# A change to a kernel

A Trainium2 kernel in raw Bass. Each change is traced through the code before it is run; then its result is given, and at the end why.

## The inputs

From the reference program:

~~~python
kernel_name = 'mk_audio_tower_d1_tok_audfeat768_r4_c40f69'
~~~

The reference program's inputs, by name, type and shape:

~~~text
x: float32 [64, 256, 192]
L0_tok_Wq: float32 [8, 16]
L0_tok_bq: float32 [8]
L0_tok_Wkv: float32 [16, 16]
L0_tok_bkv: float32 [8]
L0_attn_Wq: float32 [192, 768]
L0_attn_Wk: float32 [192, 192]
L0_attn_Wv: float32 [192, 192]
L0_attn_Wo: float32 [768, 192]
L0_ffn_in_weight: float32 [768, 192]
L0_ffn_in_bias: float32 [768]
L0_ffn_out_weight: float32 [768, 192]
~~~

## The kernel

This version passes the check below.

~~~python
from contextlib import ExitStack
import numpy as np
import concourse.bass as bass
from concourse import mybir
ALU = mybir.AluOpType
ACT = mybir.ActivationFunctionType
F32 = mybir.dt.float32
F32R = mybir.dt.float32r
BF16 = mybir.dt.bfloat16
AX_X = mybir.AxisListType.X
P = 128
D = 192
D2 = D - P
DP = 2 * P
T = 16
T2 = T // 2
NH, NKV, HD = 12, 3, 64
REP = NH // NKV
DQ, DKV = NH * HD, NKV * HD
BANKW = 384
HALF = HD // 2
HID = 768
NM = HID // P
SCALE = float(np.float32((HD * 4 / 12) ** -0.5))
TOK_SCALE = float(np.float32(1.0) / np.sqrt(np.float32(D)))
EPS = 1e-5
HEADS = (0, 4, 1, 5, 2, 6, 3, 7, 8, 10, 9, 11)
SLOT = {h: h if h < 8 else (8, 9, 10, 11)[h - 8] for h in range(NH)}
SCORE_ORDER = (8, 4, 9, 5, 0, 6, 1, 7, 2, 10, 3, 11)
BANK_ENDS = (7, 3, 11)
NEG = -1e30
def const_tables():
    inv = (1.0 / np.power(np.float32(10000.0), np.arange(0, HD, 2, dtype=np.float32) / np.float32(HD))).astype(np.float32)
    fr = np.outer(np.arange(P, dtype=np.float32), inv).astype(np.float32)
    cos, sin = np.cos(fr).astype(np.float32), np.sin(fr).astype(np.float32)
    row = np.arange(P)
    token = (row + P // 2) % P
    blk = (token[:, None] // T2 == row[None, :] // T2)
    return {
        "ident": np.eye(P, dtype=np.float32),
        "rope_c": np.concatenate([cos, cos], 1)[token],
        "rope_s": np.concatenate([sin, -sin], 1)[token],
        "rope_qc": (np.concatenate([cos, cos], 1)[token] * np.float32(SCALE)).astype(np.float32),
        "rope_qs": (np.concatenate([sin, -sin], 1)[token] * np.float32(SCALE)).astype(np.float32),
        "score_mask": np.where(blk, 0.0, NEG).astype(np.float32),
        "block_ones": (row[:, None] // T == np.arange(P // 2)[None, :] // T2).astype(np.float32),
    }
def program(nc, x, w_tok, b_tok, bq_row, w_att1, w_att2, wo, w_in1, w_in2, b_in, w_out,
            c_ident, c_rope_c, c_rope_s, c_rope_qc, c_rope_qs, c_mask, c_blk, out):
    NSEQ = x.shape[0]
    NP = NSEQ // 2
    with ExitStack() as ctx:
        def sb(name, shape, dt=F32):
            return ctx.enter_context(nc.sbuf_tensor(name, shape, dt))
        def sem(name):
            return ctx.enter_context(nc.semaphore(name))
        RING = [ctx.enter_context(nc.psum_tensor(f"ring{a}", [P, 1536], F32)) for a in range(2)]
        B6 = ctx.enter_context(nc.psum_tensor("bank6", [P, 512], F32))
        B7 = ctx.enter_context(nc.psum_tensor("bank7", [P, 512], F32))
        ident, rope_c, rope_s = sb("ident", [P, P]), sb("rope_c", [P, HD]), sb("rope_s", [P, HD])
        rope_qc, rope_qs = sb("rope_qc", [P, HD]), sb("rope_qs", [P, HD])
        smask, blk = sb("smask", [P, P]), sb("blk", [P, P // 2])
        half_neg, warm = sb("half_neg", [P, 2]), sb("warm", [P, 2])
        wrep = sb("wrep", [P, 3, T2])
        bd_qk, bd_vqv = sb("bd_qk", [P, P]), sb("bd_vqv", [P, 3, P // 2])
        bqk_row, bias_rows = sb("bqk_row", [P, DP]), sb("bias_rows", [P, 2])
        bias_sc = sb("bias_sc", [P, 1])
        w_raw1, w_raw2 = sb("w_raw1", [P, 1152]), sb("w_raw2", [P, 1152])
        WH1, WL1, W2S = (sb(n, [P, 1152], F32R) for n in ("WH1", "WL1", "W2S"))
        wo_sb = sb("wo_sb", [P, NM, D])
        win_raw = sb("win_raw", [P, 2 * HID])
        FH1, FL1, F2S = (sb(n, [P, HID], F32R) for n in ("FH1", "FL1", "F2S"))
        b_hid, wout_sb = sb("b_hid", [P, NM]), sb("wout_sb", [P, NM, D])
        x_sb = sb("x_sb", [P, 2, 2, D])
        x2_sb = sb("x2_sb", [P, 2, 2 * D2])
        qkT1, qkT2 = sb("qkT1", [P, 2, DP]), sb("qkT2", [P, DP])
        t_q = sb("t_q", [P, 2, D])
        t_s, t_e, t_a, t_aT = (sb(n, [P, 2, P]) for n in ("t_s", "t_e", "t_a", "t_aT"))
        t_neg, t_sum, t_rs = (sb(n, [P, 2]) for n in ("t_neg", "t_sum", "t_rs"))
        t_v, h_next, h_cur = (sb(n, [P, 2, D]) for n in ("t_v", "h_next", "h_cur"))
        st1, mv1, ve1, rs1 = sb("st1", [P, 2, 6]), sb("mv1", [P, 2, 2]), sb("ve1", [P, 2]), sb("rs1", [P, 2])
        xn = sb("xn", [P, 2, DP])
        XH, XL = sb("XH", [P, 2, DP], F32R), sb("XL", [P, 2, DP], F32R)
        rot_c, rot_s = sb("rot_c", [P, 2, DQ + DKV]), sb("rot_s", [P, 2, DQ + DKV])
        q_tok, k_tok = sb("q_tok", [P, 2, DQ]), sb("k_tok", [P, 2, DP])
        qkT = sb("qkT", [P, 2, DQ + DP])
        m_neg, e_sum, e_rcp = (sb(n, [P, 2, NH]) for n in ("m_neg", "e_sum", "e_rcp"))
        E, ET = sb("E", [P, 2, NH * P]), sb("ET", [P, 2, NH * P])
        v_tok, OT = sb("v_tok", [P, 2, DKV]), sb("OT", [P, 2, DQ])
        h2, h2_kept = sb("h2", [P, 2, D]), sb("h2_kept", [P, 2, D])
        st2, mv2, ve2, rs2 = sb("st2", [P, 2, 6]), sb("mv2", [P, 2, 2]), sb("ve2", [P, 2]), sb("rs2", [P, 2])
        hn = sb("hn", [P, 2, DP])
        HH, HL = sb("HH", [P, 2, 2, P], F32R), sb("HL", [P, 2, 2, P], F32R)
        G, out_sb = sb("G", [P, NM, 2 * P]), sb("out_sb", [P, 2, D])
        s_const, s_w1, s_w2, s_w3 = sem("s_const"), sem("s_w1"), sem("s_w2"), sem("s_w3")
        s_scaled, s_bd, s_hi, s_lo, s_zero, s_warm = (
            sem(n) for n in ("s_scaled", "s_bd", "s_hi", "s_lo", "s_zero", "s_warm"))
        s_warm_exp = sem("s_warm_exp")
        pool_passed, dve_passed = sem("pool_passed"), sem("dve_passed")
        x_loaded = sem("x_loaded")
        qkT_mm, s_mm, aT_mm, h_mm = (sem(n) for n in ("qkT_mm", "s_mm", "aT_mm", "h_mm"))
        tqk_out, s_masked, s_max = (sem(n) for n in ("tqk_out", "s_masked", "s_max"))
        t_exp, t_rcp, t_norm = sem("t_exp"), sem("t_rcp"), sem("t_norm")
        aT_out, vq_out, h_out = sem("aT_out"), sem("vq_out"), sem("h_out")
        ln1_st, ln1_mv, ln1_ve, ln1_rs, xn_out = (
            sem(n) for n in ("ln1_st", "ln1_mv", "ln1_ve", "ln1_rs", "xn_out"))
        h_kept = sem("h_kept")
        xT_mm, XH_out, XL_out = sem("xT_mm"), sem("XH_out"), sem("XL_out")
        qkv_mm = sem("qkv_mm")
        rot_out = sem("rot_out")
        v_out, q_out = sem("v_out"), sem("q_out")
        qT_mm, qT_out = sem("qT_mm"), sem("qT_out")
        sc_mm, low_mm, max_out, exp_out = sem("sc_mm"), sem("low_mm"), sem("max_out"), sem("exp_out")
        rcp_out, prob_out = sem("rcp_out"), sem("prob_out")
        ET_mm, ET_act, ET_dve = sem("ET_mm"), sem("ET_act"), sem("ET_dve")
        pv_mm, OT_out = sem("pv_mm"), sem("OT_out")
        y_mm, h2_out, h2_copied = sem("y_mm"), sem("h2_out"), sem("h2_copied")
        ln2_st, ln2_mv, ln2_ve, ln2_rs, hn_out = (
            sem(n) for n in ("ln2_st", "ln2_mv", "ln2_ve", "ln2_rs", "hn_out"))
        hT_mm, HH_out, HL_out = sem("hT_mm"), sem("HH_out"), sem("HL_out")
        hid_mm = sem("hid_mm")
        gelu_out = sem("gelu_out")
        ffn_mm, res_out, stored = sem("ffn_mm"), sem("res_out"), sem("stored")
        x_dram = x.rearrange("s (i r) d -> s r i d", i=2)
        block = ctx.enter_context(nc.Block())
        def need(eng, s, value):
            if not isinstance(value, int) or value > 0:
                eng.wait_ge(s, value)
        def wait_apart(eng, passed, *waits):
            for s, v in waits:
                need(eng, s, v)
            eng.sem_inc(passed, 1)
        def run(eng, step):
            step(-1, False, True, False)
            step(0, True, True, False)
            step(1, True, True, True)
            with eng.Fori(2, NP - 1) as p:
                step(p, True, True, True)
            step(NP - 1, True, False, True)
            step(NP, False, False, True)
        @block.sync
        def _(sp):
            for dst, src in ((wrep[:].rearrange("p j s -> p (j s)"), w_tok), (blk[:], c_blk), (bias_rows[:], b_tok),
                             (bqk_row[:, 0:P], bq_row)):
                sp.dma_start(dst, src).then_inc(s_w1, 16)
            def load(n):
                for a in range(2):
                    rows = x_dram[bass.ds(2 * n + a, 1)].rearrange("o r i d -> (o r) i d")
                    sp.dma_start(x_sb[:, :, a, :], rows).then_inc(x_loaded, 16)
                    sp.dma_start(x2_sb[:, :, a * D2:(a + 1) * D2], rows[:, :, P:D]).then_inc(x_loaded, 16)
            def load_ahead(p):
                sp.wait_ge(s_mm, p + 2)
                load(p + 2)
            def store(n):
                sp.wait_ge(res_out, n + 1)
                for k in range(2):
                    sp.dma_start(out[bass.ds(2 * n, 2), k * D2:(k + 1) * D2].rearrange("a r d -> r a d"),
                                 out_sb[(1 - k) * D2:(2 - k) * D2]).then_inc(stored, 16)
            load(0)
            for dst, src in ((smask, c_mask), (ident, c_ident), (rope_c, c_rope_c), (rope_s, c_rope_s),
                             (rope_qc, c_rope_qc), (rope_qs, c_rope_qs)):
                sp.dma_start(dst[:], src).then_inc(s_const, 16)
            load_ahead(-1)
            load_ahead(0)
            load_ahead(1)
            store(0)
            with sp.Fori(2, NP - 2) as p:
                load_ahead(p)
                store(p - 1)
            for n in range(NP - 3, NP):
                store(n)
            sp.wait_ge(stored, 32 * NP)
        @block.scalar
        def _(act):
            act.wait_ge(x_loaded, 64)
            for dst, src in ((w_raw1, w_att1), (w_raw2, w_att2)):
                act.dma_start(dst[:], src).then_inc(s_w2, 16)
            for dst, src in ((win_raw[:, 0:HID], w_in1), (win_raw[:, HID:2 * HID], w_in2), (b_hid[:], b_in),
                             (wo_sb[:], wo.rearrange("(m r) d -> r m d", r=P)),
                             (wout_sb[:], w_out.rearrange("(m r) d -> r m d", r=P))):
                act.dma_start(dst, src).then_inc(s_w3, 16)
            act.wait_ge(s_w2, 16 * 2)
            nc.scalar.copy(WH1[:], w_raw1[:]).then_inc(s_hi, 1)
            nc.scalar.copy(W2S[:], w_raw2[:]).then_inc(s_hi, 1)
            def step(p, att, tok, ffn):
                n = p + 1
                def qk_turned(a):
                    for b in range(2):
                        c = slice(512 * b, 512 * (b + 1))
                        act.wait_ge(qT_mm, 4 * p + 2 * a + b + 1)
                        nc.scalar.copy(qkT[:, a, c], RING[a][:, c]).then_inc(qT_out, 1)
                def score_exp(a, g):
                    act.wait_ge(max_out, 6 * p + 3 * a + g + 1)
                    for s in range(REP * g, REP * (g + 1)):
                        last = nc.scalar.activation(E[:, a, s * P:(s + 1) * P], RING[a][:, s * P:(s + 1) * P], ACT.Exp,
                                                    bias=m_neg[:, a, s:s + 1], accum_out=e_sum[:, a, s:s + 1])
                    last.then_inc(exp_out, 1)
                def late_probs_turned(g):
                    act.wait_ge(ET_mm, 6 * p - 3 + g + 1)
                    nc.scalar.copy(ET[:, 1, 512 * g:512 * (g + 1)],
                                   RING[1][:, 512 * g:512 * (g + 1)]).then_inc(ET_act, 1)
                def heads_out(a, q):
                    for b, c in enumerate((slice(0, 512), slice(512, DQ))):
                        act.wait_ge(pv_mm, 4 * q + 2 * a + b + 1)
                        nc.scalar.copy(OT[:, a, c], RING[a][:, c]).then_inc(OT_out, 1)
                def tok_vq(i, bank):
                    act.wait_ge(s_masked, 2 * n + i + 1)
                    for k, (dst, bias) in enumerate(((t_v, bias_rows[:, 1:2]), (t_q, bias_sc[:]))):
                        r0 = (i ^ k) * (P // 2)
                        rows = slice(r0, r0 + P // 2)
                        nc.scalar.activation(dst[rows], bank[rows, 0:2 * D].rearrange("p (a d) -> p a d", a=2),
                                             ACT.Identity, bias=bias[rows]).then_inc(vq_out, 1)
                if ffn:
                    late_probs_turned(0)
                    late_probs_turned(2)
                if att:
                    qk_turned(0)
                if ffn:
                    heads_out(1, p - 1)
                if att:
                    for g in range(NKV):
                        score_exp(0, g)
                if tok:
                    if isinstance(p, int) and p == -1:
                        act.wait_ge(s_scaled, 4)
                    tok_vq(0, B6)
                    act.wait_ge(s_max, n + 1)
                    for a in range(2):
                        nc.scalar.activation(t_e[:, a, :], t_s[:, a, :], ACT.Exp, bias=t_neg[:, a:a + 1],
                                             accum_out=t_sum[:, a:a + 1]).then_inc(t_exp, 1)
                    tok_vq(1, B7)
                if ffn:
                    act.wait_ge(hT_mm, p)
                    nc.scalar.copy(HH[:].rearrange("p c a t -> p (c a t)"), B6[:]).then_inc(HH_out, 1)
                    act.wait_ge(s_warm, p)
                    nc.scalar.activation(warm[:, 0:1], warm[:, 0:1], ACT.Gelu).then_inc(s_warm, 1)
                    for m in range(NM):
                        act.wait_ge(hid_mm, 3 * (p - 1) + m // 2 + 1)
                        bank = (B7, B6, B7)[m // 2]
                        nc.scalar.activation(G[:, m, :], bank[:, (m % 2) * DP:(m % 2 + 1) * DP], ACT.Gelu,
                                             bias=b_hid[:, m:m + 1]).then_inc(gelu_out, 1)
                if att:
                    heads_out(0, p)
                if tok:
                    act.wait_ge(aT_mm, n + 1)
                    nc.scalar.copy(t_aT[:].rearrange("p a c -> p (a c)"), B7[:, 0:DP]).then_inc(aT_out, 1)
                if att:
                    qk_turned(1)
                    act.wait_ge(s_warm_exp, p + 1)
                    nc.scalar.activation(warm[:, 1:2], half_neg[:, 0:1], ACT.Exp).then_inc(s_warm_exp, 1)
                    score_exp(1, 0)
                if tok:
                    act.wait_ge(xT_mm, n + 1)
                    nc.scalar.copy(XH[:].rearrange("p a c -> p (a c)"), B7[:]).then_inc(XH_out, 1)
                    if isinstance(p, int) and p == -1:
                        act.wait_ge(s_w3, 16 * 5)
                        nc.scalar.copy(FH1[:], win_raw[:, 0:HID]).then_inc(s_hi, 1)
                        nc.scalar.copy(F2S[:], win_raw[:, HID:2 * HID]).then_inc(s_hi, 1)
                if att:
                    score_exp(1, 1)
                    score_exp(1, 2)
            run(act, step)
        @block.gpsimd
        def _(pool):
            nc.gpsimd.memset(half_neg[:], -0.5).then_inc(s_zero, 1)
            nc.gpsimd.memset(warm[:, 0:1], 0.0).then_inc(s_warm, 1)
            nc.gpsimd.memset(warm[:, 1:2], 0.0).then_inc(s_warm_exp, 1)
            def step(p, att, tok, ffn):
                n = p + 1
                def rstd2(done, a):
                    wait_apart(pool, pool_passed, (ln2_mv, done))
                    nc.gpsimd.tensor_scalar(ve2[:, a:a + 1], mv2[:, a, 1:2], EPS, None, ALU.add).then_inc(ln2_ve, 1)
                    pool.wait_ge(ln2_ve, done)
                    nc.gpsimd.tensor_tensor(rs2[:, a:a + 1], ve2[:, a:a + 1], half_neg[:, 0:1],
                                            ALU.pow).then_inc(ln2_rs, 1)
                def turned_in(a):
                    need(pool, qT_mm, 4 * (p - 1) + 2 * a + 2)
                    for b in range(3):
                        pool.wait_ge(rot_out, 6 * p + 3 * a + b + 1)
                        if b < 2:
                            c = slice(b * BANKW, (b + 1) * BANKW)
                            nc.gpsimd.tensor_tensor(q_tok[:, a, c], rot_c[:, a, c], rot_s[:, a, c],
                                                    ALU.add).then_inc(q_out, 1)
                        else:
                            c = slice(DQ, DQ + 2 * HD)
                            nc.gpsimd.tensor_tensor(k_tok[:, a, 0:2 * HD], rot_c[:, a, c], rot_s[:, a, c],
                                                    ALU.add).then_inc(q_out, 1)
                            c = slice(DQ + 2 * HD, DQ + DKV)
                            kc, ks = (r[:, a, c].rearrange("p (o d) -> p o d", o=1).broadcast_to([P, 2, HD])
                                      for r in (rot_c, rot_s))
                            nc.gpsimd.tensor_tensor(k_tok[:, a, 2 * HD:].rearrange("p (o d) -> p o d", o=2),
                                                    kc, ks, ALU.add).then_inc(q_out, 1)
                def probs(a, g, q):
                    pool.wait_ge(rcp_out, 6 * q + 3 * a + g + 1)
                    e = E[:, a, 512 * g:512 * (g + 1)].rearrange("p (h k) -> p h k", h=REP)
                    r = e_rcp[:, a, REP * g:REP * (g + 1)].rearrange("p (h o) -> p h o", o=1).broadcast_to([P, REP, P])
                    nc.gpsimd.tensor_tensor(e, e, r, ALU.mult).then_inc(prob_out, 1)
                if ffn:
                    probs(1, 2, p - 1)
                if att:
                    turned_in(0)
                if ffn:
                    rstd2(2 * p, 1)
                if att:
                    wait_apart(pool, pool_passed, (h2_out, 2 * p))
                    nc.gpsimd.tensor_copy(h_cur[:], h_next[:]).then_inc(h_kept, 1)
                if ffn:
                    wait_apart(pool, pool_passed, (h2_out, 2 * p), (res_out, p - 1))
                    nc.gpsimd.tensor_copy(h2_kept[:], h2[:]).then_inc(h2_copied, 1)
                if att:
                    for g in range(NKV):
                        probs(0, g, p)
                    turned_in(1)
                if tok:
                    wait_apart(pool, pool_passed, (ln1_mv, 2 * n + 2))
                    nc.gpsimd.tensor_scalar(ve1[:], mv1[:, :, 1], EPS, None, ALU.add).then_inc(ln1_ve, 1)
                    pool.wait_ge(ln1_ve, n + 1)
                    nc.gpsimd.tensor_tensor(rs1[:], ve1[:], half_neg[:], ALU.pow).then_inc(ln1_rs, 1)
                if att:
                    rstd2(2 * p + 1, 0)
                    probs(1, 0, p)
                    probs(1, 1, p)
            run(pool, step)
        @block.vector
        def _(dve):
            dve.wait_ge(s_w1, 16 * 4)
            nc.vector.tensor_scalar(wrep[:, 0, :], wrep[:, 0, :], TOK_SCALE, None, ALU.mult).then_inc(s_scaled, 1)
            nc.vector.tensor_scalar(bias_sc[:], bias_rows[:, 0:1], TOK_SCALE, None, ALU.mult).then_inc(s_scaled, 1)
            nc.vector.tensor_scalar(bqk_row[:, 0:P], bqk_row[:, 0:P], TOK_SCALE, None, ALU.mult).then_inc(s_scaled, 1)
            nc.vector.memset(bqk_row[:, P:DP], 0.0).then_inc(s_scaled, 1)
            dve.wait_ge(s_scaled, 4)
            blk_v = blk[:].rearrange("p (b s) -> p b s", s=T2)
            for j, dst in ((0, bd_qk[:, 0:P // 2]), (1, bd_qk[:, P // 2:P]),
                           (2, bd_vqv[:, 0]), (0, bd_vqv[:, 1]), (2, bd_vqv[:, 2])):
                nc.vector.tensor_tensor(dst.rearrange("p (b s) -> p b s", s=T2), blk_v,
                                        wrep[:, j:j + 1, :].broadcast_to([P, 8, T2]), ALU.mult).then_inc(s_bd, 1)
            def attention_lo():
                dve.wait_ge(s_hi, 2)
                nc.vector.tensor_tensor(WL1[:], w_raw1[:], WH1[:].bitcast(F32), ALU.subtract).then_inc(s_lo, 1)
                nc.vector.tensor_tensor(W2S[D2:P, :], w_raw2[D2:P, :], W2S[D2:P, :].bitcast(F32),
                                        ALU.subtract).then_inc(s_lo, 1)
            def ffn_lo():
                dve.wait_ge(s_hi, 4)
                nc.vector.tensor_tensor(FL1[:], win_raw[:, 0:HID], FH1[:].bitcast(F32), ALU.subtract).then_inc(s_lo, 1)
                nc.vector.tensor_tensor(F2S[D2:P, :], win_raw[D2:P, HID:2 * HID], F2S[D2:P, :].bitcast(F32),
                                        ALU.subtract).then_inc(s_lo, 1)
            def stats(src, st, mv, a, s_st, s_mv, done):
                nc.vector.bn_stats(st[:, a, :], src[:, a, :]).then_inc(s_st, 1)
                wait_apart(dve, dve_passed, (s_st, done))
                nc.vector.bn_aggr(mv[:, a, :], st[:, a, :]).then_inc(s_mv, 1)
            def normalise(src, mean_var, rs, dst, a):
                nc.vector.tensor_scalar(dst[:, a, 0:D], src[:, a, :], mean_var[:, a, 0:1], rs[:, a:a + 1],
                                        ALU.subtract, ALU.mult)
                return nc.vector.tensor_scalar(dst[:, a, D:DP], src[:, a, P:D], mean_var[:, a, 0:1], rs[:, a:a + 1],
                                               ALU.subtract, ALU.mult)
            def step(p, att, tok, ffn):
                n = p + 1
                def rotate(a, banks):
                    if banks[0] == 0:
                        need(dve, q_out, 8 * (p - 1) + 4 * a + 4)
                    for b in banks:
                        heads = 6 if b < 2 else NKV
                        src = RING[a][:, 512 * b:512 * b + heads * HD]
                        c = slice(b * BANKW, b * BANKW + heads * HD)
                        dve.wait_ge(qkv_mm, 6 * p + 3 * a + b + 1)
                        cos_t, sin_t = (rope_qc, rope_qs) if b < 2 else (rope_c, rope_s)
                        cos = cos_t[:].rearrange("p (o d) -> p o d", o=1).broadcast_to([P, heads, HD])
                        sin = sin_t[:].rearrange("p (o t d) -> p o t d", o=1, t=2).broadcast_to([P, heads, 2, HALF])
                        nc.vector.tensor_tensor(rot_c[:, a, c].rearrange("p (h d) -> p h d", d=HD),
                                                src.rearrange("p (h d) -> p h d", d=HD), cos, ALU.mult)
                        nc.vector.tensor_tensor(rot_s[:, a, c].rearrange("p (h t d) -> p h t d", t=2, d=HALF),
                                                src.rearrange("p (h t d) -> p h t d", t=2, d=HALF)[:, :, ::-1, :],
                                                sin, ALU.mult).then_inc(rot_out, 1)
                def v_out_of_psum(a):
                    need(dve, pv_mm, 4 * (p - 1) + 2 * a + 2)
                    nc.vector.tensor_copy(v_tok[:, a], RING[a][:, 1024 + DKV:1024 + 2 * DKV]).then_inc(v_out, 1)
                def key_max(a):
                    for g in range(NKV):
                        dve.wait_ge(sc_mm, 6 * p + 3 * a + (2, 1, 3)[g])
                        nc.vector.tensor_reduce(
                            m_neg[:, a, REP * g:REP * (g + 1)],
                            RING[a][:, 512 * g:512 * (g + 1)].rearrange("p (h k) -> p h k", k=P),
                            AX_X, ALU.max, negate=True).then_inc(max_out, 1)
                def probs_turned(a, g, q):
                    dve.wait_ge(ET_mm, 6 * q + 3 * a + g + 1)
                    nc.vector.tensor_copy(ET[:, a, 512 * g:512 * (g + 1)],
                                          RING[a][:, 512 * g:512 * (g + 1)]).then_inc(ET_dve, 1)
                def sums_inverted(a, g, q):
                    dve.wait_ge(exp_out, 6 * q + 3 * a + g + 1)
                    own = slice(REP * g, REP * (g + 1))
                    nc.vector.reciprocal(e_rcp[:, a, own], e_sum[:, a, own]).then_inc(rcp_out, 1)
                def residual(a, done):
                    dve.wait_ge(y_mm, done)
                    nc.vector.tensor_tensor(h2[:, a, :], RING[a][:, 1024:1024 + D], h_cur[:, a, :],
                                            ALU.add).then_inc(h2_out, 1)
                    dve.wait_ge(h2_out, done)
                    stats(h2, st2, mv2, a, ln2_st, ln2_mv, done)
                if att:
                    rotate(0, (0,))
                if ffn:
                    sums_inverted(1, 2, p - 1)
                if att:
                    rotate(0, (1, 2))
                    v_out_of_psum(0)
                if tok:
                    dve.wait_ge(qkT_mm, n + 1)
                    if isinstance(p, int) and p == -1:
                        dve.wait_ge(s_bd, 5)
                    nc.vector.tensor_tensor(qkT1[:], B6[:].rearrange("p (a c) -> p a c", a=2),
                                            bqk_row[:].rearrange("p (o c) -> p o c", o=1).broadcast_to([P, 2, DP]), ALU.add)
                    nc.vector.tensor_tensor(qkT2[:], B7[:, 0:DP], bqk_row[:], ALU.add).then_inc(tqk_out, 1)
                if ffn:
                    probs_turned(1, 1, p - 1)
                if att:
                    key_max(0)
                if ffn:
                    residual(1, 2 * p)
                if att:
                    sums_inverted(0, 0, p)
                    sums_inverted(0, 1, p)
                if ffn:
                    dve.wait_ge(ln2_rs, 2 * p)
                    normalise(h2, mv2, rs2, hn, 1).then_inc(hn_out, 1)
                if att:
                    sums_inverted(0, 2, p)
                if tok:
                    if isinstance(p, int) and p == -1:
                        dve.wait_ge(s_const, 16 * 6)
                    dve.wait_ge(s_mm, n + 1)
                    for a, bank in enumerate((B6, B7)):
                        nc.vector.tensor_tensor(t_s[:, a, :], bank[:, 2 * D:2 * D + P], smask[:],
                                                ALU.add).then_inc(s_masked, 1)
                    dve.wait_ge(s_masked, 2 * n + 2)
                    nc.vector.tensor_reduce(t_neg[:], t_s[:], AX_X, ALU.max, negate=True).then_inc(s_max, 1)
                if att:
                    rotate(1, (0, 1))
                if ffn:
                    dve.wait_ge(HH_out, p)
                    nc.vector.tensor_tensor(HL[:].rearrange("p c a t -> p (c a t)"), B6[:],
                                            HH[:].rearrange("p c a t -> p (c a t)").bitcast(F32),
                                            ALU.subtract).then_inc(HL_out, 1)
                if att:
                    rotate(1, (2,))
                    v_out_of_psum(1)
                if tok:
                    if isinstance(p, int) and p == -1:
                        attention_lo()
                    dve.wait_ge(t_exp, 2 * n + 2)
                    nc.vector.reciprocal(t_rs[:], t_sum[:]).then_inc(t_rcp, 1)
                    dve.wait_ge(t_rcp, n + 1)
                    for a in range(2):
                        nc.vector.tensor_scalar(t_a[:, a, :], t_e[:, a, :], t_rs[:, a:a + 1], None,
                                                ALU.mult).then_inc(t_norm, 1)
                if isinstance(p, int) and p == 0:
                    ffn_lo()
                if att:
                    for g in range(NKV):
                        probs_turned(0, g, p)
                if tok:
                    dve.wait_ge(h_mm, n + 1)
                    need(dve, h_kept, n)
                    nc.vector.tensor_tensor(h_next[:], B6[:, 0:2 * D].rearrange("p (a d) -> p a d", a=2), t_q[:],
                                            ALU.add).then_inc(h_out, 1)
                    dve.wait_ge(h_out, n + 1)
                    for a in range(2):
                        nc.vector.bn_stats(st1[:, a, :], h_next[:, a, :]).then_inc(ln1_st, 1)
                    wait_apart(dve, dve_passed, (ln1_st, 2 * n + 2))
                    for a in range(2):
                        nc.vector.bn_aggr(mv1[:, a, :], st1[:, a, :]).then_inc(ln1_mv, 1)
                if att:
                    dve.wait_ge(h_kept, p + 1)
                    need(dve, h2_copied, p)
                    residual(0, 2 * p + 1)
                if tok:
                    dve.wait_ge(ln1_rs, n + 1)
                    need(dve, xT_mm, n)
                    for a in range(2):
                        normalise(h_next, mv1, rs1, xn, a).then_inc(xn_out, 1)
                if att:
                    key_max(1)
                if tok:
                    dve.wait_ge(XH_out, n + 1)
                    nc.vector.tensor_tensor(XL[:].rearrange("p a c -> p (a c)"), B7[:],
                                            XH[:].rearrange("p a c -> p (a c)").bitcast(F32),
                                            ALU.subtract).then_inc(XL_out, 1)
                if att:
                    dve.wait_ge(ln2_rs, 2 * p + 1)
                    need(dve, hT_mm, p)
                    normalise(h2, mv2, rs2, hn, 0).then_inc(hn_out, 1)
                    sums_inverted(1, 0, p)
                if ffn:
                    dve.wait_ge(ffn_mm, 2 * p)
                    need(dve, stored, 32 * (p - 1))
                    dve.wait_ge(h2_copied, p)
                    nc.vector.tensor_tensor(out_sb[:], B6[:, 0:2 * D].rearrange("p (a d) -> p a d", a=2), h2_kept[:],
                                            ALU.add).then_inc(res_out, 1)
                if att:
                    sums_inverted(1, 1, p)
            run(dve, step)
        @block.tensor
        def _(pe):
            def group(out_ap, terms):
                for i, (lhsT, rhs) in enumerate(terms):
                    last = nc.tensor.matmul(out_ap, lhsT, rhs, start=(i == 0), stop=(i == len(terms) - 1))
                return last
            def step(p, att, tok, ffn):
                n = p + 1
                first = {-1: "tok", 0: "att", 1: "ffn"}.get(p) if isinstance(p, int) else None
                def qkv(a, banks=range(3)):
                    need(pe, h2_out, 2 * (p - 1) + a + 1)
                    x1h, x2h, x1l, x2l = XH[:, a, 0:P], XH[:, a, P:DP], XL[:, a, 0:P], XL[:, a, P:DP]
                    for b in banks:
                        c = slice(b * BANKW, (b + 1) * BANKW)
                        group(RING[a][:, 512 * b:512 * b + BANKW],
                              ((x1h, WH1[:, c]), (x1h, WL1[:, c]), (x1l, WH1[:, c]),
                               (x2h, W2S[:, c]), (x2l, W2S[:, c]))).then_inc(qkv_mm, 1)
                def qk_turned(a):
                    for t in range(8):
                        if t in (0, 3, 6):
                            pe.wait_ge(q_out, 8 * p + 4 * a + (1, 2, 4)[t // 3])
                        src = q_tok[:, a, t * P:(t + 1) * P] if t < 6 else k_tok[:, a, (t - 6) * P:(t - 5) * P]
                        last = nc.tensor.transpose(RING[a][:, t * P:(t + 1) * P], src, ident[:])
                        if t % 4 == 3:
                            last.then_inc(qT_mm, 1)
                def ffn_second(a):
                    if tok and a == 0:
                        pe.wait_ge(h_out, n + 1)
                    for m in range(NM):
                        if m in (0, 4):
                            pe.wait_ge(gelu_out, 6 * (p - 1) + (4 if m == 0 else 6))
                        last = nc.tensor.matmul(B6[:, a * D:(a + 1) * D], G[:, m, a * P:(a + 1) * P], wout_sb[:, m, :],
                                                start=(m == 0), stop=(m == NM - 1))
                    last.then_inc(ffn_mm, 1)
                def scores(a):
                    pe.wait_ge(qT_out, 4 * p + 2 * a + 2)
                    pe.wait_ge(v_out, 2 * p + a + 1)
                    for h in SCORE_ORDER:
                        t, half = divmod(HEADS.index(h), 2)
                        if h == 10:
                            pe.wait_ge(low_mm, 2 * p + a + 1)
                        rows, s, k0 = slice(half * HD, (half + 1) * HD), SLOT[h], DQ + (P if h >= 8 else 0)
                        last = nc.tensor.matmul(RING[a][:, s * P:(s + 1) * P], qkT[rows, a, t * P:(t + 1) * P],
                                                qkT[rows, a, k0:k0 + P], start=True, stop=True)
                        if h in BANK_ENDS:
                            last.then_inc(sc_mm, 1)
                        if h == 9:
                            last.then_inc(low_mm, 1)
                def probs_turned(a, g, q):
                    pe.wait_ge(prob_out, 6 * q + 3 * a + g + 1)
                    for s in range(REP * g, REP * (g + 1)):
                        last = nc.tensor.transpose(RING[a][:, s * P:(s + 1) * P], E[:, a, s * P:(s + 1) * P], ident[:])
                    last.then_inc(ET_mm, 1)
                def probs_v(a, q):
                    for b, (cols, pair) in enumerate((((0, 512), (0, 1)), ((1024, 1280), (2, 2)))):
                        if a == 0:
                            pe.wait_ge(ET_dve, 4 * q + 2 + b)
                        else:
                            pe.wait_ge(ET_act, 2 * q + 1 + b)
                            if b == 0:
                                pe.wait_ge(ET_dve, 4 * q + 4)
                        n_cols = cols[1] - cols[0]
                        for k, g in enumerate(pair):
                            src = ET[:, a, cols[0] + k * n_cols:cols[1] + k * n_cols]
                            last = nc.tensor.matmul(RING[a][k * HD:(k + 1) * HD, 512 * b:512 * b + n_cols],
                                                    v_tok[:, a, g * HD:(g + 1) * HD], src, start=True, stop=True)
                        last.then_inc(pv_mm, 1)
                def ffn_first():
                    pe.wait_ge(HH_out, p)
                    for j, bank in enumerate((B7, B6, B7)):
                        if j == 0:
                            if tok:
                                pe.wait_ge(vq_out, 4 * n + 4)
                            else:
                                pe.wait_ge(XL_out, NP)
                        if j == 2:
                            pe.wait_ge(gelu_out, 6 * (p - 1) + 2)
                        for m in (2 * j, 2 * j + 1):
                            c = slice(m * P, (m + 1) * P)
                            h1h, h2h = (HH[:, k].rearrange("p a t -> p (a t)") for k in range(2))
                            h1l, h2l = (HL[:, k].rearrange("p a t -> p (a t)") for k in range(2))
                            for i, (w, h) in enumerate(((FH1, h1h), (FL1, h1h), (F2S, h2h), (FH1, h1l), (F2S, h2l))):
                                if m == 0 and i == 3:
                                    pe.wait_ge(HL_out, p)
                                last = nc.tensor.matmul(bank[:, (m % 2) * DP:(m % 2 + 1) * DP], w[:, c], h,
                                                        start=(i == 0), stop=(i == 4))
                        last.then_inc(hid_mm, 1)
                qk_columns = (slice(1, 3), slice(0, 4, 3))
                def tok_qk_rest():
                    pe.wait_ge(x_loaded, 64 * (n + 1))
                    if isinstance(p, int) and p >= 0:
                        need(pe, XL_out, n)
                    for i in range(2):
                        dst = B7[:, 0:DP].rearrange("p (b c) -> p b c", b=4)[:, qk_columns[i]]
                        nc.tensor.matmul(dst, x2_sb[:, i], bd_qk[:], start=True, stop=True)
                def tok_qk():
                    need(pe, res_out, n - 2)
                    for i in range(2):
                        for a in range(2):
                            dst = B6[:, a * DP:(a + 1) * DP].rearrange("p (b c) -> p b c", b=4)[:, qk_columns[i]]
                            last = nc.tensor.matmul(dst, x_sb[:, i, a, 0:P], bd_qk[:], start=True, stop=True)
                    last.then_inc(qkT_mm, 1)
                def tok_v_scores():
                    pe.wait_ge(tqk_out, n + 1)
                    for i, bank in enumerate((B6, B7)):
                        nc.tensor.matmul(bank[:, 0:2 * D], bd_vqv[:, i:i + 2].rearrange("p b c -> p (b c)"),
                                         x_sb[:, i].rearrange("p a d -> p (a d)"), start=True, stop=True)
                    for a, bank in enumerate((B6, B7)):
                        own = slice(a * D2, (a + 1) * D2)
                        last = group(bank[:, 2 * D:2 * D + P], (
                            (qkT1[:, a, 0:P], qkT1[:, a, P:DP]), (qkT2[own, 0:P], qkT2[own, P:DP])))
                    last.then_inc(s_mm, 1)
                def tok_probs_turned():
                    pe.wait_ge(vq_out, 4 * n + 4)
                    if ffn:
                        pe.wait_ge(gelu_out, 6 * p)
                    if first == "tok":
                        pe.wait_ge(s_const, 16 * 6)
                    for a in range(2):
                        pe.wait_ge(t_norm, 2 * n + a + 1)
                        last = nc.tensor.transpose(B7[:, a * P:(a + 1) * P], t_a[:, a, :], ident[:])
                    last.then_inc(aT_mm, 1)
                def tok_h():
                    pe.wait_ge(aT_out, n + 1)
                    for a in range(2):
                        last = nc.tensor.matmul(B6[:, a * D:(a + 1) * D], t_aT[:, a, :], t_v[:, a, :],
                                                start=True, stop=True)
                    last.then_inc(h_mm, 1)
                def x_turned():
                    for a in range(2):
                        pe.wait_ge(xn_out, 2 * n + a + 1)
                        nc.tensor.transpose(B7[:, a * DP:a * DP + P], xn[:, a, 0:P], ident[:])
                        last = nc.tensor.transpose(B7[:, a * DP + P:(a + 1) * DP], xn[:, a, P:DP], ident[:])
                    last.then_inc(xT_mm, 1)
                def hn_turned():
                    pe.wait_ge(hn_out, 2 * p)
                    if tok:
                        pe.wait_ge(vq_out, 4 * n + 2)
                    else:
                        need(pe, res_out, p - 1)
                    for c in range(2):
                        for a in range(2):
                            last = nc.tensor.transpose(B6[:, (2 * c + a) * P:(2 * c + a + 1) * P],
                                                       hn[:, a, c * P:(c + 1) * P], ident[:])
                    last.then_inc(hT_mm, 1)
                def output(a, q):
                    if first == "att":
                        pe.wait_ge(s_w3, 16 * 5)
                    for t in range(6):
                        if t % 4 == 0:
                            pe.wait_ge(OT_out, 4 * q + 2 * a + t // 4 + 1)
                        last = nc.tensor.matmul(RING[a][:, 1024:1024 + D], OT[:, a, t * P:(t + 1) * P], wo_sb[:, t, :],
                                                start=(t == 0), stop=(t == 5))
                    last.then_inc(y_mm, 1)
                if first == "tok":
                    pe.wait_ge(s_bd, 5)
                if first == "att":
                    pe.wait_ge(s_lo, 2)
                if first == "ffn":
                    pe.wait_ge(s_lo, 4)
                if att:
                    pe.wait_ge(XH_out, p + 1)
                    pe.wait_ge(XL_out, p + 1)
                    qkv(0)
                if tok:
                    tok_qk_rest()
                    tok_qk()
                if ffn:
                    for g in range(NKV):
                        probs_turned(1, g, p - 1)
                if att:
                    qk_turned(0)
                if ffn:
                    probs_v(1, p - 1)
                if att:
                    scores(0)
                if ffn:
                    output(1, p - 1)
                if tok:
                    tok_v_scores()
                if att:
                    qkv(1)
                if ffn:
                    hn_turned()
                if att:
                    for g in range(NKV):
                        probs_turned(0, g, p)
                if ffn:
                    ffn_first()
                if att:
                    probs_v(0, p)
                if tok:
                    tok_probs_turned()
                if att:
                    qk_turned(1)
                if tok:
                    tok_h()
                if att:
                    output(0, p)
                    scores(1)
                if ffn:
                    ffn_second(0)
                if tok:
                    x_turned()
                if ffn:
                    ffn_second(1)
            run(pe, step)
def laid_out(x, tok_Wq, tok_bq, tok_Wkv, tok_bkv, Wq, Wk, Wv, Wo, in_weight, in_bias, out_weight):
    order = [h * HD + d for h in HEADS for d in range(HD)]
    w_att = np.concatenate([Wq[:, order], Wk, Wv], axis=1)
    w_in = in_weight.T
    return {
        "x": x,
        "w_tok": np.tile(np.concatenate([tok_Wq.T, tok_Wkv.T], axis=1), (P // T, 1)),
        "b_tok": np.tile(np.stack([tok_bq, tok_bkv], axis=1), (P // T2, 1)),
        "bq_row": np.tile(tok_bq[None, :], (P, P // T2)),
        "w_att1": w_att[0:P], "w_att2": np.concatenate([w_att[P:D], w_att[P:D]], axis=0),
        "wo": Wo[order],
        "w_in1": w_in[0:P], "w_in2": np.concatenate([w_in[P:D], w_in[P:D]], axis=0),
        "b_in": in_bias.reshape(NM, P).T,
        "w_out": out_weight,
    }
_INS = ["x", "L0_tok_Wq", "L0_tok_bq", "L0_tok_Wkv", "L0_tok_bkv", "L0_attn_Wq", "L0_attn_Wk", "L0_attn_Wv",
        "L0_attn_Wo", "L0_ffn_in_weight", "L0_ffn_in_bias", "L0_ffn_out_weight"]
def kernel(**inputs):
    import numpy as _np
    import concourse.bacc as _bacc
    from concourse import mybir as _mybir
    from concourse.bass_utils import run_bass_kernel_spmd as _run
    nc = _bacc.Bacc("TRN2", target_bir_lowering=False, num_devices=1)
    arrays, args = {}, []
    given = laid_out(*(_np.asarray(inputs[name]) for name in _INS))
    for name, a in list(given.items()) + list(const_tables().items()):
        a = _np.ascontiguousarray(a)
        arrays[f"in_{name}_dram"] = a
        args.append(nc.dram_tensor(f"in_{name}_dram", a.shape, _mybir.dt.from_np(a.dtype), kind="ExternalInput").ap())
    out = nc.dram_tensor("out_dram", (64, 128, 192), _mybir.dt.float32, kind="ExternalOutput").ap()
    program(nc, *args, out)
    r = _run(nc, [arrays], core_ids=[0])
    return r.results[0]["out_dram"]
~~~

## The check

Each version is built for the chip and then run in the instruction-level simulator with its race detector on. The run must end, and the outputs must be finite and agree with the reference within bounds. A version can fail by a data race, a semaphore race, a deadlock, NaN or inf, wrong values, a read of memory that it has not written, or a refusal by the build. The simulator fills memory that was never written with NaN and refuses most reads of bytes that still belong to an earlier tile.

## Change 1, to the kernel above

~~~diff
--- before.py
+++ after.py
@@ -73,7 +73,7 @@
         b_hid, wout_sb = sb("b_hid", [P, NM]), sb("wout_sb", [P, NM, D])
         x_sb = sb("x_sb", [P, 2, 2, D])
         x2_sb = sb("x2_sb", [P, 2, 2 * D2])
-        qkT1, qkT2 = sb("qkT1", [P, 2, DP]), sb("qkT2", [P, DP])
+        qkT1, qT2, kT2 = sb("qkT1", [P, 2, DP]), sb("qT2", [P, 2, P]), sb("kT2", [P, P])
         t_q = sb("t_q", [P, 2, D])
         t_s, t_e, t_a, t_aT = (sb(n, [P, 2, P]) for n in ("t_s", "t_e", "t_a", "t_aT"))
         t_neg, t_sum, t_rs = (sb(n, [P, 2]) for n in ("t_neg", "t_sum", "t_rs"))
@@ -95,7 +95,7 @@
         s_const, s_w1, s_w2, s_w3 = sem("s_const"), sem("s_w1"), sem("s_w2"), sem("s_w3")
         s_scaled, s_bd, s_hi, s_lo, s_zero, s_warm = (
             sem(n) for n in ("s_scaled", "s_bd", "s_hi", "s_lo", "s_zero", "s_warm"))
-        s_warm_exp = sem("s_warm_exp")
+        s_warm_exp, s_padded = sem("s_warm_exp"), sem("s_padded")
         pool_passed, dve_passed = sem("pool_passed"), sem("dve_passed")
         x_loaded = sem("x_loaded")
         qkT_mm, s_mm, aT_mm, h_mm = (sem(n) for n in ("qkT_mm", "s_mm", "aT_mm", "h_mm"))
@@ -323,6 +323,8 @@
             run(pool, step)
         @block.vector
         def _(dve):
+            for a in range(2):
+                nc.vector.memset(qT2[(1 - a) * D2:(2 - a) * D2, a, :], 0.0).then_inc(s_padded, 1)
             dve.wait_ge(s_w1, 16 * 4)
             nc.vector.tensor_scalar(wrep[:, 0, :], wrep[:, 0, :], TOK_SCALE, None, ALU.mult).then_inc(s_scaled, 1)
             nc.vector.tensor_scalar(bias_sc[:], bias_rows[:, 0:1], TOK_SCALE, None, ALU.mult).then_inc(s_scaled, 1)
@@ -408,7 +410,10 @@
                         dve.wait_ge(s_bd, 5)
                     nc.vector.tensor_tensor(qkT1[:], B6[:].rearrange("p (a c) -> p a c", a=2),
                                             bqk_row[:].rearrange("p (o c) -> p o c", o=1).broadcast_to([P, 2, DP]), ALU.add)
-                    nc.vector.tensor_tensor(qkT2[:], B7[:, 0:DP], bqk_row[:], ALU.add).then_inc(tqk_out, 1)
+                    for a in range(2):
+                        own = slice(a * D2, (a + 1) * D2)
+                        nc.vector.tensor_tensor(qT2[own, a, :], B7[own, 0:P], bqk_row[own, 0:P], ALU.add)
+                    nc.vector.tensor_copy(kT2[:], B7[:, P:DP]).then_inc(tqk_out, 1)
                 if ffn:
                     probs_turned(1, 1, p - 1)
                 if att:
@@ -604,10 +609,11 @@
                     for i, bank in enumerate((B6, B7)):
                         nc.tensor.matmul(bank[:, 0:2 * D], bd_vqv[:, i:i + 2].rearrange("p b c -> p (b c)"),
                                          x_sb[:, i].rearrange("p a d -> p (a d)"), start=True, stop=True)
+                    if isinstance(p, int) and p == -1:
+                        pe.wait_ge(s_padded, 2)
                     for a, bank in enumerate((B6, B7)):
-                        own = slice(a * D2, (a + 1) * D2)
                         last = group(bank[:, 2 * D:2 * D + P], (
-                            (qkT1[:, a, 0:P], qkT1[:, a, P:DP]), (qkT2[own, 0:P], qkT2[own, P:DP])))
+                            (qkT1[:, a, 0:P], qkT1[:, a, P:DP]), (qT2[:, a], kT2[:])))
                     last.then_inc(s_mm, 1)
                 def tok_probs_turned():
                     pe.wait_ge(vq_out, 4 * n + 4)
~~~

### Trace

1. The diff, hunk by hunk.
 - Buffers: `qkT2` [P, 256] goes; `qT2` [P, 2, 128] and `kT2` [P, 128] arrive, all fp32 in SBUF.
 - Semaphores: `s_padded` is added.
 - Vector prologue: two memsets of `qT2[(1 - a) * D2:(2 - a) * D2, a, :]`, each adding 1 to `s_padded`.
 - Vector step: the single add from `B7` becomes two half-partition adds into `qT2` and a copy into `kT2`; `tqk_out` moves to the copy.
 - Tensor `tok_v_scores`: a wait for `s_padded` at 2 when p is -1; the second score term becomes `(qT2[:, a], kT2[:])`.

2. Space and names. The per-partition tensors sum to roughly 157,300 bytes before the change, and growth is 1024 + 512 - 1024 = 512 bytes. The Trainium skill's SBUF page gives about 208 KiB usable, so tens of KiB stay free. The semaphores number under the 256 on the core, of which some are reserved. No printed line still names `qkT2`: its writer and its reader are both replaced. The local `own` is removed from the tensor code where only the old term used it, and it is defined in the new vector loop before use.

3. Which bytes of `qT2` are zeroed? D2 = 64. For a = 0 the memset covers partitions 64:128 of slot 0. For a = 1 it covers partitions 0:64 of slot 1. In each step `own` is 0:64 for a = 0 and 64:128 for a = 1, and the add writes `qT2[own, a, :]`. The four rectangles tile [128, 2, 128] exactly, without overlap. The zero halves are never overwritten later, so one memset serves all 32 trips. No cell of `qT2` is left as NaN.

4. Is all of `kT2` written from written PSUM? `tok_qk_rest` issues `nc.tensor.matmul(dst, x2_sb[:, i], bd_qk[:], ...)` for i = 0 and 1. `x2_sb[:, i]` is [128, 128], so all 128 output partitions are written. `B7[:, 0:DP]` is viewed as four blocks of 64: i = 0 writes blocks 1 and 2, i = 1 writes blocks 0 and 3. All 256 columns are therefore present, the low 128 being q and the high 128 being k. `kT2` takes `B7[:, P:DP]`, 128 columns on 128 partitions. Its former addend was `bqk_row[:, P:DP]`, which the prologue sets to 0.0, so dropping it does not alter k.

5. Is the arithmetic equal? Output rows of the x2 products are a * 64 + d, because `load` places sequence a at `x2_sb[:, :, a * D2:(a + 1) * D2]`. The old second term contracted over `own` alone. The new one contracts over 128 partitions, where `qT2[:, a]` is zero outside `own`. For a = 0, rows 64:128 contribute 0 times sequence 1's k, which is finite by step 4. For a = 1, rows 0:64 contribute 0 times sequence 0's k. The sum is unchanged. The bias on q is `bqk_row[own, 0:P]`, the scaled row on the same partitions as before. Values agree.

6. Operand legality. Each add reads one PSUM tensor and one SBUF tensor, both beginning at partition 0 or 64, and writes SBUF at that same start. Only one input is in PSUM, and there are never two SBUF tensor inputs, so the quadrant hang rule of the Trainium skill's VectorE page does not apply. The copy is fp32 out of PSUM. The matmul has K = 128, M = 128, N = 128, both operands fp32 from partition 0; its output `bank[:, 384:512]` ends at byte 2048 of the bank.

7. Accumulation bits. In each bank the 384-column V/Q product starts and stops, then `group` gives start to the qkT1 term and only stop to the second. No other group opens between them. The start clears bits over the bank but leaves the 384 finished columns' data. The second term finds its 128 columns set on all quadrants and adds.

8. Does `tqk_out` still cover every write? The increment now hangs on the fourth vector instruction: qkT1 add, qT2 half 0, qT2 half 1, kT2 copy. The skill's pages make VectorE a strict FIFO engine, and the drain keeps the next op from starting until the pipe is empty. When the copy completes, the three earlier writes have completed. None of the four reads another's output, so the stale same-engine read warned about on that page has no place here. The count remains one per trip: 1 after n = 0, 2 after n = 1, 32 at the last, matching `pe.wait_ge(tqk_out, n + 1)`.

9. Could the tensor engine see the padding unwritten? At p = -1 it waits for `s_padded` at 2; only the two memsets increment it, once each, so 2 means both. The memsets precede every vector wait, so this wait cannot block. `step(-1, ...)` is called with a Python int and tok True, so the branch is really taken. Later trips follow it in the tensor queue, and no clear exists.

10. Can a vector write hit a matmul still reading the previous `qT2` or `kT2`? Take n = 1, then any Fori trip. The vector engine waits for `qkT_mm` at n + 1 before these writes. That increment is on the last matmul of `tok_qk` for n, issued after `tok_v_scores` of n - 1, and matmuls complete in program order. Besides, the vector engine has already waited for `s_mm` at n. The write-after-read is closed.

11. PSUM bank B7. The three new reads sit between the `qkT_mm` wait and the `tqk_out` increment. The next tensor write of B7 is in `tok_v_scores`, after the wait for `tqk_out`; the work between uses RING banks. `tok_qk_rest` precedes `tok_qk`, so its B7 writes are covered by `qkT_mm`. ScalarE's earlier B7 accesses (`tok_vq`, gelu, the `t_aT` copy, XH) lie behind `XL_out` and the gelu waits which remain, and its next one waits for `s_masked`. No two engines meet in the bank.

12. Forecast. The riskiest new access is the full-height read of `qT2[:, a]`, whose unowned half is written only once. `pe.wait_ge(s_padded, 2)` closes its first read, and disjoint partitions keep it zero. Data, ordering, space and legality all close, so the version should pass.

Verdict before the run: it passes the check (chance of passing: 95 in 100).

### Result

The version passed the check. It also gave the right result on a Trainium2 chip.

## Why change 1 passed

A near version failed with a data race:

~~~text
RaceCondition: Serialization hazard (Pool instruction with Q7 core 4 writing SBUF partitions 64-79 then Pool instruction with Q7 core 0 writing SBUF partitions 64-79): the earlier instruction is Pool instruction #5 and engine Pool is only synchronized with Pool instructions through #4 when the current instruction issues; two Q7 cores both reading, or both writing, the same 16 SBUF partitions at the same time can corrupt data and hang the Pool engine (seen on trn2 hardware). Make the Pool engine wait for the earlier instruction's completion before it issues the current one.
Earlier instruction:
[cut]
~~~

From that version to this one:

~~~diff
--- before.py
+++ after.py
@@ -96,5 +96,5 @@
         s_scaled, s_bd, s_hi, s_lo, s_zero, s_warm = (
             sem(n) for n in ("s_scaled", "s_bd", "s_hi", "s_lo", "s_zero", "s_warm"))
-        s_warm_exp = sem("s_warm_exp")
+        s_warm_exp, s_padded = sem("s_warm_exp"), sem("s_padded")
         pool_passed, dve_passed = sem("pool_passed"), sem("dve_passed")
         x_loaded = sem("x_loaded")
@@ -264,6 +264,4 @@
         def _(pool):
             nc.gpsimd.memset(half_neg[:], -0.5).then_inc(s_zero, 1)
-            for a in range(2):
-                nc.gpsimd.memset(qT2[(1 - a) * D2:(2 - a) * D2, a, :], 0.0).then_inc(s_zero, 1)
             nc.gpsimd.memset(warm[:, 0:1], 0.0).then_inc(s_warm, 1)
             nc.gpsimd.memset(warm[:, 1:2], 0.0).then_inc(s_warm_exp, 1)
@@ -326,4 +324,6 @@
         @block.vector
         def _(dve):
+            for a in range(2):
+                nc.vector.memset(qT2[(1 - a) * D2:(2 - a) * D2, a, :], 0.0).then_inc(s_padded, 1)
             dve.wait_ge(s_w1, 16 * 4)
             nc.vector.tensor_scalar(wrep[:, 0, :], wrep[:, 0, :], TOK_SCALE, None, ALU.mult).then_inc(s_scaled, 1)
@@ -611,5 +611,5 @@
                                          x_sb[:, i].rearrange("p a d -> p (a d)"), start=True, stop=True)
                     if isinstance(p, int) and p == -1:
-                        pe.wait_ge(s_zero, 3)
+                        pe.wait_ge(s_padded, 2)
                     for a, bank in enumerate((B6, B7)):
                         last = group(bank[:, 2 * D:2 * D + P], (
~~~

The likeliest breaking place is the zero padding of `qT2`: `(qT2[:, a], kT2[:])` contracts 128 partitions, but each trip writes only `own`. The line `nc.vector.memset(qT2[(1 - a) * D2:(2 - a) * D2, a, :], 0.0)` fills the other half once, and `pe.wait_ge(s_padded, 2)` orders both memsets before the first read. The adds touch the complementary rectangles, so the zeros last.

The near version put those memsets on Pool, straight after `nc.gpsimd.memset(half_neg[:], -0.5)`, with no wait. In a Pool compute instruction the Q7 cores count from the operand's start partition. In `half_neg`, start 0, core 4 writes partitions 64-79. In `qT2[64:128, 0, :]`, start 64, core 0 writes the same partitions. The message names exactly core 4 then core 0 on 64-79. The instructions themselves are cut off, but no other pair fits: the second must start at partition 64, only the slot 0 memset does, and `half_neg` is the only Pool memset before it. Two cores both reading, or both writing, the same 16 partitions, with no wait or explicit drain between, is a hazard even though the bytes differ, and the message says it was seen on trn2.

On VectorE no Q7 core takes part. The Pool memsets left together, `half_neg[:]` and the two `warm` columns, all start at partition 0 and keep one core map. The core numbers in the message agree with that count.

The trace in hindsight. Steps 3, 5 and 9 decided it: the rectangles are complete, the zero half adds nothing, and the wait covers both memsets. Recounted, the old tensors total 157,292 bytes per partition and growth is 512.

Step 8 is false where it says the drain "keeps the next op from starting until the pipe is empty": the VectorE page says a next op that is not held starts earlier. Its finding needs only in-order completion on the strict FIFO queue.

The trace never asked why the memsets' engine matters, the risk that the near version met. The pass settles the doubts over padding, bank B7 and the `tqk_out` count for the simulator; the separate chip run also gave right values.

To carry over. When a one-time memset of a partition slice is added, check its engine: on Pool, an operand starting at 64 next to a full-height one starting at 0 gives the same 16 partitions to different Q7 cores, a hazard when both are read or both are written, unless a wait or an explicit drain lies between. Check too that the first full-height reader waits for every memset.
